# A change to a kernel

A Trainium2 kernel in raw Bass. Each change is traced through the code before it is run; then its result is given, and at the end why.

## The inputs

The reference program's inputs, by name, type and shape:

~~~text
x: float32 [4, 1024, 256]
cond_1024: float32 [4, 256]
ctx_1024: float32 [4, 77, 256]
mask_BxS2_bf1: bool [4, 77]
mask_SxS_bk0: bool [1024, 1024]
L0_xcond_adaLN_W: float32 [256, 2304]
L0_xcond_adaLN_b: float32 [2304]
L0_xcond_norm1_w: float32 [256]
L0_xcond_qkv_W: float32 [256, 768]
L0_xcond_attn_out_W: float32 [256, 256]
L0_xcond_normc_w: float32 [256]
L0_xcond_cq_W: float32 [256, 256]
L0_xcond_ck_W: float32 [256, 256]
L0_xcond_cv_W: float32 [256, 256]
L0_xcond_co_W: float32 [256, 256]
L0_xcond_norm2_w: float32 [256]
L0_xcond_mlp_W1: float32 [256, 1024]
L0_xcond_mlp_b1: float32 [1024]
L0_xcond_mlp_W2: float32 [1024, 256]
L0_xcond_mlp_b2: float32 [256]
L1_xcond_ln_gamma: float32 [256]
L1_xcond_ln_beta: float32 [256]
L1_xcond_Wq: float32 [256, 256]
L1_xcond_Wk: float32 [256, 256]
L1_xcond_Wv: float32 [256, 256]
L1_xcond_router_W: float32 [768, 3]
L1_xcond_router_b: float32 [3]
L1_xcond_e_w1: float32 [3, 768, 512]
L1_xcond_e_b1: float32 [3, 512]
L1_xcond_e_w2: float32 [3, 512, 256]
L1_xcond_e_b2: float32 [3, 256]
L1_xcond_gate_w1: float32 [768, 256]
L1_xcond_gate_b1: float32 [256]
L1_xcond_gate_w2: float32 [256, 256]
L1_xcond_gate_b2: float32 [256]
L1_xcond_out_w: float32 [256, 256]
L1_xcond_out_b: float32 [256]
L2_xcond_W_mod: float32 [256, 1536]
L2_xcond_b_mod: float32 [1536]
L2_xcond_W_qkv: float32 [256, 768]
L2_xcond_b_qkv: float32 [768]
L2_xcond_W_proj: float32 [256, 256]
L2_xcond_b_proj: float32 [256]
L2_xcond_W_qc: float32 [256, 256]
L2_xcond_b_qc: float32 [256]
L2_xcond_W_kvc: float32 [256, 512]
L2_xcond_b_kvc: float32 [512]
L2_xcond_W_cproj: float32 [256, 256]
L2_xcond_b_cproj: float32 [256]
L2_xcond_W_mlp1: float32 [256, 1024]
L2_xcond_b_mlp1: float32 [1024]
L2_xcond_W_mlp2: float32 [1024, 256]
L2_xcond_b_mlp2: float32 [256]
L3_xcond_Wq: float32 [256, 256]
L3_xcond_bq: float32 [256]
L3_xcond_Wkv: float32 [256, 512]
L3_xcond_bkv: float32 [512]
L3_xcond_Wp: float32 [256, 256]
L3_xcond_bp: float32 [256]
L3_xcond_Wss_q: float32 [256, 512]
L3_xcond_bss_q: float32 [512]
L3_xcond_Wss_kv: float32 [256, 512]
L3_xcond_bss_kv: float32 [512]
~~~

## The kernel

This version passes the check below. Parts that the changes do not touch are left out, as marked.

~~~python
from contextlib import ExitStack
import numpy as np
import concourse.bass as bass
from concourse import mybir
F32 = mybir.dt.float32
BF16 = mybir.dt.bfloat16
FP8 = mybir.dt.float8e4
U8 = mybir.dt.uint8
ALU = mybir.AluOpType
ACT = mybir.ActivationFunctionType
AX = mybir.AxisListType
P = 128
NB, SEQ, D = 4, 1024, 256
NT = SEQ // P
KT = D // P
H, HD = 16, 16
HG = 4
NG = H // HG
HALF = 512
NH = SEQ // HALF
NC = 77
CTX = NB * NC
MLP = 4 * D
MT_ = MLP // P
E3, RH = 3, 512
RT = RH // P
ROPE_N = SEQ // 2
SCALE = 1.0 / float(np.sqrt(HD))
SCALE1 = float(D) ** -0.5
Q_PARTS = [0, 0, 0, 1, 1, 2]
K_PARTS = [0, 1, 2, 0, 1, 0]
MASK_ROW = len(Q_PARTS) * HD
MAX_ROW = MASK_ROW + 1
ROWS = MAX_ROW + 3
LIVE = 2
LIVE_W = NT // LIVE
PACE, PACE_FEW = 0.84, 0.8
MASKED = -float(2 ** 100)
MOD0, MOD2, MODQ, MODK = 0, 9 * D, 15 * D, 17 * D
MODN = 19 * D
LN_EPS = [1e-5, 1e-5, 1e-5, 1e-5, 1e-6, 1e-6, 1e-6, 1e-5]
POOL_IDENT, POOL_AKV, POOL_WROT, POOL_CTX, POOL_ZERO = 1, 2, 3, 7, 9
MASK_TILES = [f"mask_{t}" for t in range(NT)]
PE_PREP = ["cond_T"] + MASK_TILES + ["few_sum", "mod_a", "mod_b", "mod_T", "ctx_T", "kc", "l1_kv", "wq_T", "l1_a", "vc_0", "vc_1", "vc_2"]
DVE_PREP = (["zeros", "cond_T"] + [m for t in range(NT) for m in (f"mask_bf_{t}", f"mask_{t}")]
            + ["few_rows", "few", "mod_a", "mod_b", "mod_T", "ab", "ctx_stats", "ctx_rows", "ctx_T", "kc", "kc_high", "kc_rest", "kc_middle", "kc_parts",
               "l1_kv", "wq_T", "l1_a", "vc_0", "vc_1", "vc_2", "mask_row_f", "mask_row", "v_ones"])
def pixart_kernel(nc, io):
    ctx = ExitStack()
    with ctx:
        ctx.enter_context(nc.allow_non_contiguous_dma(reason="vectors by feature, a few hundred elements each"))
        def sb(name, shape, dt=F32):
            return ctx.enter_context(nc.sbuf_tensor(name, shape, dt))
        def sem(name):
            return ctx.enter_context(nc.semaphore(name))
        X = sb("x_tok", [P, NB * NT, D])
        XN = sb("xn_tok", [P, NT, D])
        XT = sb("x_T", [P, KT, SEQ])
        BIG = sb("big", [P, 16384])
        PR = sb("probs", [P, 2, HG, SEQ])
        V = sb("v_self", [P, NT, H, 32])
        W = sb("weights", [P, 4096])
        MM = sb("mask_T", [P, NT, SEQ], FP8)
        VG = sb("v_group", [P, NT, HG, 32])
        OT = sb("o_T", [P, SEQ])
        WG = sb("w_gated", [P, KT, D])
        GATE = sb("gate_bc", [P, D])
        BIASB = sb("bias_bc", [P, D])
        BV = sb("bias_v_bc", [P, D])
        NHLF = sb("eps_tile", [P, NT])
        ident = sb("ident", [P, P])
        identb = sb("ident_b", [P, P], BF16)
        bigI = sb("ident_masked", [P, P], BF16)
        MODC = sb("mod_cols", [P, MODN // P, NB])
        AB = sb("ln_affine", [P, 8, KT, 2, NB])
        LNW = sb("ln_weights", [P, 5, KT])
        QB = sb("q_bias", [P, 8, KT])
        B1 = sb("mlp_b1", [P, 2, MT_])
        ST = sb("bn_stats", [P, NT, 6])
        MV = sb("mean_var", [P, NT, 2])
        RS = sb("rstd", [P, NT])
        MHALF = sb("minus_half", [P, NT])
        NMP = sb("max_halves", [P, HG, NT, NH])
        NM = sb("row_max", [P, H, NT])
        NMT = sb("row_max_T", [P, P])
        NMR = sb("row_max_rest", [P, P])
        NMB = sb("row_max_parts", [P, 3, P], BF16)
        REC = sb("recip", [P, NT, HG])
        condT = sb("cond_T", [P, KT, NB])
        csT = sb("silu_cond_T", [P, KT, NB])
        A1 = sb("l1_scores_w", [P, KT, NB, NC + E3])
        V1T = sb("l1_v_T", [P, KT, NB, NC])
        NMK = sb("ring_marks", [P, 2])
        AKV = sb("l3_kv_scale", [P, KT, NB])
        NMG = sb("group_max", [P, HG * NT])
        CST = sb("ctx_stats", [NC, NB, 6])
        CMV = sb("ctx_mean_var", [NC, NB, 2])
        MARK = sb("settled", [P, 136], BF16)
        CRS = sb("ctx_rstd", [NC, 2, NB])
        PS = ctx.enter_context(nc.psum_tensor("ps", [P, 8, HALF], F32))
        PSB = PS[:, :, :].bitcast(BF16)
        bigb = BIG[:, :].bitcast(BF16)
        QS = bigb[:, 0:16384].rearrange("p (h n) -> p h n", h=H)
        KS = bigb[:, 16384:32768].rearrange("p (h n) -> p h n", h=H)
        HT = BIG[:, 0:8192].rearrange("p (m n) -> p m n", m=MT_)
        W1 = BIG[:, 8192:10240].rearrange("p (k m) -> p k m", k=KT)
        W2 = BIG[:, 10240:12288].rearrange("p (k m) -> p k m", k=MT_)
        GATEM, BIASM = BIG[:, 12288:12544], BIG[:, 12544:12800]
        KC = BIG[:, 12800:13824].bitcast(BF16)[0:ROWS].rearrange("p (h n) -> p h n", h=H)
        VC = BIG[:, 13824:14336].rearrange("p (h d) -> p h d", h=H)
        prf = PR[:, :, :, :].rearrange("p a b c -> p (a b c)")
        QKP = prf[:, 0:6144].bitcast(BF16).rearrange("p (a t n) -> p a t n", a=3, t=4)
        FR = prf[:, 6144:7168].rearrange("p (a n) -> p a n", a=2)
        RR = prf[:, 7168:8192].rearrange("p (a n) -> p a n", a=2)
        T12 = OT[:, :].rearrange("p (a n) -> p a n", a=2)
        Wqkv = W[:, 0:1536].rearrange("p (k m) -> p k m", k=KT)
        Wrot = W[:, 1536:2560].rearrange("p (k m) -> p k m", k=KT)
        Wo = W[:, 2560:3072].rearrange("p (k m) -> p k m", k=KT)
        Wcq = W[:, 3072:3584].rearrange("p (k m) -> p k m", k=KT)
        Wco = W[:, 3584:4096].rearrange("p (k m) -> p k m", k=KT)
        xnf = XN[:, :, :].rearrange("p a b -> p (a b)")
        COS, SIN = xnf[:, 0:ROPE_N], xnf[:, ROPE_N:2 * ROPE_N]
        MWB = BIG[:, 0:KT * MODN].rearrange("p (k m) -> p k m", k=KT)
        MBIAS = BIG[0:NB, 9728:9728 + MODN]
        MROW = prf[0:NB, 0:MODN]
        KCW = prf[:, 4864:4864 + 3072].rearrange("p (l k m) -> p l k m", l=3, k=KT)
        vf = V[:, :, :, :].rearrange("p a b c -> p (a b c)")
        BV3 = prf[:, 7936:8192]
        CTK = vf[0:NC, 0:3072].rearrange("p (v b m) -> p v b m", v=3, b=NB)
        condR = vf[0:NB, 3072:3072 + D]
        CXT = xnf[:, 0:3 * KT * CTX].rearrange("p (v k n) -> p v k n", v=3, k=KT)
        xtf = XT[:, :, :].rearrange("p a b -> p (a b)")
        W1K = xtf[:, 0:512].rearrange("p (k m) -> p k m", k=KT)
        W1V = xtf[:, 512:1024].rearrange("p (k m) -> p k m", k=KT)
        W1Q = xtf[:, 1024:1536].rearrange("p (k m) -> p k m", k=KT)
        W1QT = xtf[:, 1536:2048].rearrange("p (k m) -> p k m", k=KT)
        KCF = BIG[:, 0:3072].rearrange("p (l k b n) -> p l k b n", l=3, k=KT, b=NB)
        KCR = BIG[:, 3072:6144].rearrange("p (l k b n) -> p l k b n", l=3, k=KT, b=NB)
        KCP = BIG[:, 6144:10752].bitcast(BF16).rearrange("p (a l k b n) -> p a l k b n", a=3, l=3, k=KT, b=NB)
        VCS = BIG[:, 10752:12800].rearrange("p (b h d) -> p b h d", b=NB, h=H)
        K1T = OT[:, 0:KT * CTX].rearrange("p (k n) -> p k n", k=KT)
        MKB = WG[:, :, :].rearrange("p a b -> p (a b)").bitcast(BF16)[:, 0:SEQ]
        MKU = xnf.bitcast(U8).rearrange("p (t n) -> p t n", t=NT)
        MRU = GATE[0:NB, 0:32].bitcast(U8)[:, 0:NC]
        MRF = BIASB[0:NB, 0:P]
        MRB = NMR[0:NB, 0:64].bitcast(BF16)
        MRZ = NMT[0:NB, 0:64].bitcast(BF16)
        FEW_T, FEW_D, FEW_Q = NMP[:, 0], NMP[:, 1, :, 0], NMP[:, 2, 0, 0:1]
        FEW = NMP[0:1, 3, 0, 0:1].bitcast(mybir.dt.int32)
        HE = BIG[:, 0:8192].rearrange("p (a r n) -> p a r n", a=2, r=RT)
        GT = BIG[:, 8192:10240].rearrange("p (r n) -> p r n", r=KT)
        ROU = BIG[:, 10240:12288].rearrange("p (t m) -> p t m", t=NT)
        PX = BIG[:, 12288:12288 + 640].rearrange("p (t n) -> p t n", t=NT)
        PT = BIG[:, 12928:13952]
        TG = BIG[:, 13952:14976].rearrange("p (a n) -> p a n", a=2)
        YG = BIG[:, 14976:16000].rearrange("p (a n) -> p a n", a=2)
        EW1 = prf[:, 0:6144].rearrange("p (k e m) -> p k e m", k=4, e=E3)
        GW1 = prf[:, 6144:7680].rearrange("p (k m) -> p k m", k=6)
        EW1A = vf[:, 0:3072].rearrange("p (k e m) -> p k e m", k=KT, e=E3)
        EW2 = W[:, 0:3072].rearrange("p (k m) -> p k m", k=E3 * RT)
        GW2 = W[:, 3072:3584].rearrange("p (k m) -> p k m", k=KT)
        OW = W[:, 3584:4096].rearrange("p (k m) -> p k m", k=KT)
        VE = vf[0:NC, 0:1796]
        mmf = MM[:, :, :].rearrange("p a b -> p (a b)").bitcast(F32)
        V1B = mmf[:, 0:KT * NC].rearrange("p (k n) -> p k n", k=KT)
        ANC = mmf[:, 160:160 + 14 * NB].rearrange("p (m b) -> p m b", m=14)
        ANB = mmf[:, 224:238]
        RWT = mmf[:, 240:240 + 6 * E3].rearrange("p (k e) -> p k e", k=6)
        RB = mmf[:, 260:263]
        RAC = mmf[:, 264:264 + NB * E3].rearrange("p (b e) -> p b e", b=NB)
        RL = mmf[:, 280:280 + NT * E3].rearrange("p (t e) -> p t e", t=NT)
        RM = mmf[:, 304:304 + NT]
        RP = mmf[:, 312:312 + NT * E3].rearrange("p (t e) -> p t e", t=NT)
        NX1 = mmf[:, 336:336 + NT]
        SX1 = mmf[:, 344:344 + NT]
        SR1 = mmf[:, 352:352 + NT]
        B2T = mmf[:, 360:360 + KT * E3].rearrange("p (k e) -> p k e", k=KT)
        B2O = mmf[0:E3, 368:368 + D]
        OBB = mmf[0:E3, 624:624 + D]
        GB2 = mmf[0:1, 880:880 + D]
        ONE = mmf[0:1, 1136:1136 + P]
        PTR = OT[0:E3, :]
        QKd = nc.dram_tensor("qk_parts", [3, 2 * D, SEQ], BF16, kind="Internal").ap()
        KCd = nc.dram_tensor("kc_parts", [3, 3, D, NB * P], BF16, kind="Internal").ap()
        VCd = nc.dram_tensor("vc_rows", [3, NB, P, H * 32], F32, kind="Internal").ap()
        MODd = nc.dram_tensor("mod_rows", [NB, MODN], F32, kind="Internal").ap()
        MKd = nc.dram_tensor("mask_rows", [2, NB, P], BF16, kind="Internal").ap()
        def sems(prefix, names):
            return [sem(prefix + n) for n in names.split()]
        x_in, cond_in, modw_in, ctx_in, l1w_in, const_in, small_in = sems("", "x_in cond_in mod_w_in ctx_in l1_w_in const_in small_in")
        mask_in = sems("mask_in_", "first second")
        maskrow_in, kc_out, vc_out, mod_out, mrow_out = sems("", "mask_row_in kc_out vc_out mod_out mask_row_out")
        pe_prep, dve_prep, pool_prep, act_prep, pool_go = sems("", "pe_prep dve_prep pool_prep act_prep ctx_mean_var")
        w_in = [sem(f"w_in{l}") for l in range(4)]
        ln_st, ln_mv, ln_ep, ln_rs, ln_norm, ln_tp, ln_xt_a, ln_xt_d = sems("ln_", "stats mean_var eps rstd rows turned xT_act xT_dve")
        qk_ps, qk_t, qk_f, qk_h, qk_r, qk_m, qk_l, qk_out, cq_out = sems("qk_", "ps products full high rest middle low out cross_out")
        cs_in, krow_in, cst_a, cst_b = sems("", "cos_sin_in const_rows_in cross_stack0_in cross_stack1_in")
        stack_in = [sem(f"stack_in{g}") for g in range(NG)]
        v_ps, v_sb, vg_in, ring_full, ring_free = sems("", "v_ps v_rows v_group_in ring_full ring_free")
        nm_done, nmt_sb, nm_p1, nm_p2, nm_p3, nm_p4, nm_in = sems("nm_", "done turned high rest middle low in")
        st_full, ex_done, pv_done, acc_out, rec_done, at_done = sems("", "scores_T_full exp_done pv_done acc_out recip_done att_rows")
        c_full, c_free, c_nmT, c_nmt, c_p1, c_p2, c_p3, c_p4, c_nm_in = sems("c_", "max_full max_free nm_turned nm_sb nm_high nm_rest nm_middle nm_low nm_in")
        c_st, c_ex, c_pv, c_acc, c_tp, c_rec, c_at, kc_in = sems("c_", "scores_full exp_done pv_done acc_out turned recip att_rows kc_in")
        o_tp, o_xt_a, o_xt_d, o_ps, o_done = sems("o_", "turned xT_act xT_dve ps added")
        gate_in, bias_in, wg_done, bg_done, biased = sems("", "gate_in bias_in w_gated bias_gated biased")
        mg_in, mw_in, m_ps, m_h, m_ops, m_done, m_w2g, m_bg, m_biased = sems("m_", "gate_in w_in ps hidden out_ps added w2_gated bias_gated biased")
        v_zero, v_one, few_own = sems("", "v_zeroed v_ones few_differences")
        (e_v1b, e_ve, e_vesb, e_sc, e_mx, e_mxs, e_rl, e_px, e_sr, e_pxn, e_pt, e_ptsb, e_rt, e_r1, e_r2, e_r3, e_rex, e_r4, e_r5, e_rp, e_rpt, e_rptsb, e_hps, e_hsb, e_ops,
         e_ho, e_rot, e_rx_a, e_rx_d, e_fin, e_tg, e_yg, e_fd, e_pro, e_prd) = sems(
            "e_", "v_batch ve_ps ve_sb scores max max_scaled logits exp recip probs_n turned turned_sb router r_sum r_max r_shift r_exp r_den r_recip r_probs r_turned r_turned_sb "
            "hidden_ps hidden out_ps mixed mix_turned mixT_act mixT_dve fin_ps tanh gated added anchors_ps anchors")
        y_out = sem("y_out")
        mod_chunks = [(a, min(a + HALF, z)) for lo, z in ((MOD0, MOD2), (MOD2, MODQ), (MODQ, MODK), (MODK, MODN)) for a in range(lo, z, HALF)]
        places = [0, 0, 0]
        def settle(eng):
            e = 2 if eng is nc.scalar else 1 if eng is nc.vector else 0
            own, one = MARK[32 * e:32 * e + 1, places[e]:places[e] + 1], ident[32 * e:32 * e + 1, 0:1]
            places[e] += 1
            if eng is nc.scalar:
                eng.activation(own, one, ACT.Copy)
            elif eng is nc.vector:
                eng.memset(own, 0.0)
            else:
                eng.tensor_tensor(own, one, one, ALU.add)
        def at(names, name):
            return names.index(name) + 1
        def colview(ap):
            return ap.rearrange("(c p) -> p c", p=P)
        def rowsview(ap):
            return ap.rearrange("(k p) m -> p k m", p=P)
        def bcast(ap, n=P):
            return ap.rearrange("(a m) -> a m", a=1).broadcast_to([n, ap.shape[0]])
        block = ctx.enter_context(nc.Block())
        L = ["L0_xcond_", "L1_xcond_", "L2_xcond_", "L3_xcond_"]
        L0, L1, L2, L3 = L
        def norm(l, b, i):
            return {0: 3 * b, 1: b + 12, 2: 3 * b + 16, 3: b + 28}[l] + i
        def selfs(l, b):
            return {0: b, 2: b + 4}[l]
        def crosses(l, b):
            return {0: b, 2: b + 4, 3: b + 8}[l]
        def outs(l, b, i):
            return {0: 2 * b, 2: 2 * b + 8, 3: b + 16}[l] + i
        def qsteps(l, b, i):
            return {0: 12 * b, 2: 12 * b + 48, 3: 4 * b + 96}[l] + 8 * i
        def krows(l, b, i):
            return 24 + b + 1 if l == 3 else {0: 0, 2: 12}[l] + 3 * b + 2 + i
        def mlps(l, b):
            return {0: b, 2: b + 4}[l]
        def gates(l, b, i):
            return {0: 2 * b, 2: b + 8}[l] + i
        def biases(l, b, i):
            return {2: 2 * b, 3: b + 8}[l] + i
        def key_tiles(few):
            return list(range(NT - LIVE, NT)) if few else list(range(NT))
        def weight(few):
            return LIVE_W if few else 1
        def max_uses(few):
            if few:
                return [("max", j, 2 * i, None) for j in range(HG) for i in range(NT // 2)]
            return [("max", j, qt, hf) for j in range(HG) for qt in range(NT) for hf in range(NH)]
        def ring_order(few, with_max, with_tail):
            units = max_uses(few) if with_max else []
            at = min(len(units), 3 if few else 8)
            return units[:at] + ([("tail",)] if with_tail else []) + units[at:] + ([("nm",)] if with_max else [])
        class Pace:
            def __init__(self, few, with_max, with_tail):
                self.order, self.done, self.work = ring_order(few, with_max, with_tail), 0, 0
                scores, pv = len(key_tiles(few)) * HG * NH * (2 if few else 1), len(key_tiles(few)) * NH * 4
                self.until = (scores + pv) * (PACE_FEW if few else PACE)
            def due(self, work):
                self.work += work
                upto = min(len(self.order), int(len(self.order) * self.work / self.until))
                ops, self.done = self.order[self.done:upto], max(upto, self.done)
                return ops
        class Ring:
            def __init__(self, start, few, banks=2):
                self.start, self.few, self.banks, self.used, self.n, self.back = start, few, banks, 0, 0, 1
            def count(self):
                return self.start + self.used
            def bank(self):
                return self.n % self.banks
            def use(self, op):
                if op[0] == "max":
                    self.used += weight(self.few)
                    self.n += 1
                    self.back = weight(self.few) * (self.banks - 1)
                else:
                    self.used += 2
                    self.back = 1
        PRO_BANKS = 4
        MAXN = HG * NT * NH
        PRO = MAXN + 2
        BODY = MAXN + 2 + 2
        RINGN = PRO + (BODY - 2) + 2 * BODY + 2 + 2
        def ring_at(s, g):
            if isinstance(g, int) and g == 0:
                return s * RINGN + PRO
            return s * RINGN + PRO + (BODY - 2) + (g - 1) * BODY
        @block.sync
        def _(sp):
            sp.dma_start(condR, io["cond_1024"]).then_inc(cond_in, 16)
            sp.dma_start(ident[:, :], io["ident"]).then_inc(const_in, 16)
            for t in range(0, NT, 4):
                sp.dma_start(MKU[:, t:t + 4, :], io["self_mask"][t * P:(t + 4) * P, :].rearrange("(t p) k -> p t k", p=P)).then_inc(mask_in[t // 4], 16)
            sp.dma_start(MWB[:, :, MOD0:MOD2], rowsview(io[L0 + "adaLN_W"])).then_inc(modw_in, 16)
            sp.dma_start(MWB[:, :, MOD2:MODQ], rowsview(io[L2 + "W_mod"])).then_inc(modw_in, 16)
            sp.dma_start(MWB[:, :, MODQ:MODK], rowsview(io[L3 + "Wss_q"])).then_inc(modw_in, 16)
            sp.dma_start(MWB[:, :, MODK:MODN], rowsview(io[L3 + "Wss_kv"])).then_inc(modw_in, 16)
            for a, z, n in ((MOD0, MOD2, L0 + "adaLN_b"), (MOD2, MODQ, L2 + "b_mod"), (MODQ, MODK, L3 + "bss_q"), (MODK, MODN, L3 + "bss_kv")):
                sp.dma_start(MBIAS[:, a:z], bcast(io[n], NB)).then_inc(modw_in, 16)
            sp.dma_start(CTK[:, 0], io["ctx_1024"].rearrange("b s d -> s b d")).then_inc(ctx_in, 16)
            for i, n in enumerate((L0 + "norm1_w", L0 + "normc_w", L0 + "norm2_w", L1 + "ln_gamma", L1 + "ln_beta")):
                sp.dma_start(LNW[:, i, :], colview(io[n])).then_inc(small_in, 16)
            for i, ap in enumerate((io[L2 + "b_qkv"][0:D], io[L2 + "b_qkv"][D:2 * D], io[L2 + "b_qc"], io[L3 + "bq"], io[L2 + "b_kvc"][0:D], io[L3 + "bkv"][0:D])):
                sp.dma_start(QB[:, i, :], colview(ap)).then_inc(small_in, 16)
            sp.dma_start(B1[:, 0, :], colview(io[L0 + "mlp_b1"])).then_inc(small_in, 16)
            sp.dma_start(B1[:, 1, :], colview(io[L2 + "b_mlp1"])).then_inc(small_in, 16)
            sp.dma_start(BV[:, :], bcast(io[L2 + "b_kvc"][D:2 * D])).then_inc(small_in, 16)
            sp.dma_start(BV3, bcast(io[L3 + "bkv"][D:2 * D])).then_inc(small_in, 16)
            sp.dma_start(MRU, io["cross_mask"]).then_inc(maskrow_in, 16)
            sp.dma_start(KCW[:, 0, :, 0:D], rowsview(io[L0 + "ck_W"])).then_inc(ctx_in, 16)
            sp.dma_start(KCW[:, 0, :, D:2 * D], rowsview(io[L0 + "cv_W"])).then_inc(ctx_in, 16)
            sp.dma_start(KCW[:, 1], rowsview(io[L2 + "W_kvc"])).then_inc(ctx_in, 16)
            sp.dma_start(KCW[:, 2], rowsview(io[L3 + "Wkv"])).then_inc(ctx_in, 16)
            for w, n in ((W1K, "Wk"), (W1V, "Wv"), (W1Q, "Wq")):
                sp.dma_start(w, rowsview(io[L1 + n])).then_inc(l1w_in, 16)
            for b in range(NB):
                sp.dma_start(A1[:, :, b, NC:NC + E3], rowsview(io[L1 + "router_W"][0:D, :])).then_inc(l1w_in, 16)
            for b in range(NB):
                sp.dma_start(X[:, b * NT:(b + 1) * NT, :], io["x"][b].rearrange("(t p) d -> p t d", p=P)).then_inc(x_in, 16)
            sp.dma_start(Wqkv, rowsview(io[L0 + "qkv_W"])).then_inc(w_in[0], 16)
            for w, n in ((Wo, "attn_out_W"), (Wcq, "cq_W"), (Wco, "co_W")):
                sp.dma_start(w, rowsview(io[L0 + n])).then_inc(w_in[0], 16)
            sp.wait_ge(dve_prep, at(DVE_PREP, "mod_b"))
            sp.dma_start(MODd, MROW).then_inc(mod_out, 16)
            sp.wait_ge(dve_prep, at(DVE_PREP, "kc_parts"))
            for a in range(3):
                for l in range(3):
                    sp.dma_start(KCd[a, l].rearrange("(k p) n -> p k n", p=P), KCP[:, a, l].rearrange("p k b n -> p k (b n)")).then_inc(kc_out, 16)
            for l in range(3):
                sp.wait_ge(dve_prep, at(DVE_PREP, f"vc_{l}"))
                sp.dma_start(VCd[l].rearrange("b p n -> p b n"), VCS.rearrange("p b h d -> p b (h d)")).then_inc(vc_out, 16)
            sp.wait_ge(dve_prep, at(DVE_PREP, "mask_row"))
            sp.dma_start(MKd[0], MRB).then_inc(mrow_out, 16)
            sp.dma_start(MKd[1], MRZ).then_inc(mrow_out, 16)
            sp.wait_ge(mod_out, 16)
            sp.wait_ge(kc_out, 9 * 16)
            sp.wait_ge(vc_out, 3 * 16)
            sp.wait_ge(mrow_out, 2 * 16)
            sp.wait_ge(pe_prep, len(PE_PREP))
            sp.wait_ge(dve_prep, len(DVE_PREP))
            def load_gate(l, b, chunk, dst, done):
                base = {0: MOD0, 2: MOD2}[l]
                sp.dma_start(dst[:, :], MODd[bass.ds(b, 1), base + chunk * D:base + (chunk + 1) * D].broadcast_to([P, D])).then_inc(done, 16)
            def self_dma(l, b):
                s, n = selfs(l, b), norm(l, b, 0)
                sp.wait_ge(ln_tp, 2 * n + 2)
                if l == 0:
                    sp.dma_start(COS, io["cos"]).then_inc(cs_in, 16)
                    sp.dma_start(SIN, io["sin"]).then_inc(cs_in, 16)
                load_gate(l, b, 2, GATE, gate_in)
                if l == 2:
                    sp.dma_start(BIASB[:, :], bcast(io[L2 + "b_proj"])).then_inc(bias_in, 16)
                sp.dma_start(QS[MASK_ROW:ROWS], io["q_rows"].rearrange("r (h n) -> r h n", h=H)).then_inc(krow_in, 16)
                sp.dma_start(KS[MASK_ROW:ROWS], io["k_rows"].rearrange("r (h n) -> r h n", h=H)).then_inc(krow_in, 16)
                for tile in range(4):
                    sp.wait_ge(qk_l, qsteps(l, b, 0) + 2 * tile + 2)
                    sp.dma_start(QKd[:, tile * P:(tile + 1) * P, :].rearrange("a p n -> p a n"), QKP[:, :, tile, :]).then_inc(qk_out, 16)
                    if tile % 2 == 0:
                        continue
                    sp.wait_ge(qk_out, s * 64 + 16 * tile + 16)
                    for g in (tile - 1, tile):
                        for r in range(6):
                            for st, part, f0 in ((QS, Q_PARTS[r], (tile - 1) * P), (KS, K_PARTS[r], tile * P)):
                                src = QKd[part, f0 + (g % 2) * 64:f0 + (g % 2) * 64 + 64, :].rearrange("(h d) n -> d h n", d=HD)
                                sp.dma_start(st[r * HD:(r + 1) * HD, g * HG:(g + 1) * HG, :], src).then_inc(stack_in[g], 16)
                for g in range(NG):
                    sp.wait_ge(nm_p4, s * NG + g + 1)
                    for a in range(3):
                        sp.dma_start(QS[MAX_ROW + a:MAX_ROW + a + 1, g * HG:(g + 1) * HG, :].rearrange("p h (t n) -> p (h t) n", n=P),
                                     NMB[0:HG * NT, a, :]).then_inc(nm_in, 16)
            def cross_dma(l, b):
                c, n = crosses(l, b), norm(l, b, 0 if l == 3 else 1)
# ... lines 385 to 446 left out
        def _(pe):
            def mm(out, lhsT, rhs, first=True, last=True):
                return pe.matmul(out, lhsT, rhs, start=first, stop=last)
# ... lines 450 to 515 left out
            def norm_pe(n):
                for t in range(NT):
                    pe.wait_ge(ln_norm, n * 8 + t + 1)
                    for ft in range(KT):
                        last = pe.transpose(PS[:, ft * 2 + t // 4, (t % 4) * P:(t % 4 + 1) * P], XN[:, t, ft * P:(ft + 1) * P], ident[:, :])
                    if t % 4 == 3:
                        last.then_inc(ln_tp, 1)
            def project_pe(n, tiles, free, f0):
                for i, (w, col, rot) in enumerate(tiles):
                    for hf in range(NH):
                        st = 2 * i + hf
                        if i == 0:
# ... lines 528 to 556 left out
            def attend_pe(l, s, few):
                masked = l == 0
                tiles, w = key_tiles(few), weight(few)
                def max_scores(h, qt, hf, bank):
                    k0, n = ((NT - LIVE) * P, LIVE * P) if few else (hf * HALF, HALF)
                    for i in range(HALF // n):
                        q = slice((qt + i) * P, (qt + i + 1) * P)
                        last = mm(PS[:, bank, i * n:(i + 1) * n], QS[0:MASK_ROW, h, q].rearrange("p a n -> p (a n)"),
                                  KS[0:MASK_ROW, h, k0:k0 + n].rearrange("p a n -> p (a n)"), True, not masked)
                        if masked:
                            for m in range(n // P):
                                last = mm(PS[:, bank, i * n + m * P:i * n + (m + 1) * P], MM[:, k0 // P + m, q], bigI[:, :], False, m == n // P - 1)
                    last.then_inc(ring_full, w)
                def ring_op(op, ring, g):
                    if op[0] == "max":
                        pe.wait_ge(ring_free, ring.count() - ring.back)
                        max_scores(bass.ds(g * HG + op[1], 1), op[2], op[3], ring.bank())
# ... lines 574 to 583 left out
                def pv(g, i, hf, peeled0):
                    if hf == 0:
                        pe.wait_ge(ex_done, (s * NG + g) * 32 + (4 * i + 4) * w)
                    if i == 0 and hf == 0:
                        pe.wait_ge(vg_in, s * NG + g + 1)
                        if not peeled0:
                            pe.wait_ge(acc_out, s * NG + g)
                    for j in range(HG):
                        last = mm(PS[32 * j:32 * j + 32, 6 + hf, :], VG[:, tiles[i], j, :], PR[:, i % 2, j, hf * HALF:(hf + 1) * HALF], i == 0, i == len(tiles) - 1)
                    if hf:
                        last.then_inc(pv_done, w)
                def body(g, with_max, with_tail, peeled0=False):
                    ring = Ring(ring_at(s, g), few)
                    pace = Pace(few, with_max, with_tail)
                    if with_max:
                        wait_stack(g + 1)
                    def turn(work):
                        for op in pace.due(work):
                            ring_op(op, ring, g - 1 if op[0] == "tail" else g + 1)
                    pe.wait_ge(nm_in, (s * NG + g + 1) * 48)
                    for k in range(len(tiles) * HG):
                        i, j = k // HG, k % HG
                        kt = tiles[i]
                        if k >= 2 or not peeled0:
                            pe.wait_ge(ex_done, (s * NG + g) * 32 + (k - 1) * w)
                        h = g * HG + j
                        for hf in range(NH):
                            last = mm(PS[:, 2 + 2 * (k % 2) + hf, :], KS[0:ROWS, bass.ds(h, 1), kt * P:(kt + 1) * P].rearrange("p a n -> p (a n)"),
                                      QS[0:ROWS, bass.ds(h, 1), hf * HALF:(hf + 1) * HALF].rearrange("p a n -> p (a n)"), True, not masked)
# ... lines 613 to 616 left out
                            turn(2 if few else 1)
                        if j in (1, 2) and i >= 1:
                            pv(g, i - 1, j - 1, peeled0)
                            turn(HG)
                    for hf in range(NH):
                        pv(g, len(tiles) - 1, hf, peeled0)
                        turn(HG)
                    assert pace.done == len(pace.order)
                def wait_stack(g):
                    if isinstance(g, int):
                        pe.wait_ge(stack_in[g], (s + 1) * 192)
                    else:
                        for i in range(NG):
                            pe.wait_ge(stack_in[i], (s + 1) * 192)
# ... lines 631 to 643 left out
                ring = Ring(ring_at(s, NG - 1) + 2, few)
                ring_op(("tail",), ring, NG - 1)
            def out_pe(l, b, i, att_sem, att_val, w, gated):
                o = outs(l, b, i)
# ... lines 648 to 663 left out
            def cross_pe(l, b):
# ... lines 665 to 681 left out
                def pv(g):
                    pe.wait_ge(c_ex, c * H + 4 * g + 4)
                    if g:
                        pe.wait_ge(c_acc, c * NG + g)
                    for hf in range(NH):
                        for j in range(HG):
                            last = mm(PS[32 * j:32 * j + 32, 6 + hf, :], VC[:, g * HG + j, :], PR[:, g % 2, j, hf * HALF:(hf + 1) * HALF])
                    last.then_inc(c_pv, 1)
                def tail(g):
                    pe.wait_ge(c_acc, c * NG + g + 1)
                    if g:
                        pe.wait_ge(c_at, c * 8 + 2 * g)
                    for qt in range(NT):
                        last = pe.transpose(PS[:, qt // 4, (qt % 4) * P:(qt % 4 + 1) * P], OT[:, qt * P:(qt + 1) * P], ident[:, :])
                    last.then_inc(c_tp, 1)
                for h in range(H):
                    if h >= 2:
                        pe.wait_ge(c_ex, c * H + h - 1)
                    for hf in range(NH):
                        last = mm(PS[:, 2 + 2 * (h % 2) + hf, :], KC[0:ROWS, h, :], QS[0:ROWS, h, hf * HALF:(hf + 1) * HALF])
                    last.then_inc(c_st, 1)
                    if h >= 5 and h % 4 == 1:
                        pv(h // 4 - 1)
                    if h >= 7 and h % 4 == 3:
                        tail(h // 4 - 1)
                pv(NG - 1)
                tail(NG - 1)
            def mlp_pe(l, b):
                m_, n = mlps(l, b), norm(l, b, 2)
                pe.wait_ge(mw_in, (m_ + 1) * 32)
                for i in range(MT_ * NH):
                    m, hf = i // 2, i % 2
                    if i < 2:
# ... lines 715 to 728 left out
            def layer02_pe(l, b):
                norm_pe(norm(l, b, 0))
                self_pe(l, b)
                out_pe(l, b, 0, at_done, (selfs(l, b) + 1) * 8, WG, gates(l, b, 0))
                norm_pe(norm(l, b, 1))
                cross_pe(l, b)
                out_pe(l, b, 1, c_at, (crosses(l, b) + 1) * 8, WG if l == 0 else Wco, gates(l, b, 1) if l == 0 else None)
                norm_pe(norm(l, b, 2))
                mlp_pe(l, b)
# ... lines 738 to 781 left out
                def hidden(q, w, col):
                    hf = q % 2
                    if q >= 4:
                        pe.wait_ge(e_hsb, b * 28 + q - 3)
                    for kt in range(KT):
                        mm(PS[:, 4 + q % 4, :], w(kt), XT[:, kt, hf * HALF:(hf + 1) * HALF], kt == 0, False)
                    mm(PS[:, 4 + q % 4, :], VE[:, col:col + P], PT[0:NC, hf * HALF:(hf + 1) * HALF], False, True).then_inc(e_hps, 1)
                def expert_out(e):
                    pe.wait_ge(e_hsb, b * 28 + 4 + 8 * e + 8)
                    for t in range(NT):
                        o = e * NT + t
                        if o >= 4:
                            pe.wait_ge(e_ho, b * 24 + o - 3)
                        for r in range(RT):
                            last = mm(PS[:, o % 4, 0:D], HE[:, e % 2, r, t * P:(t + 1) * P], EW2[:, e * RT + r, :], r == 0, r == RT - 1)
                        last.then_inc(e_ops, 1)
# ... lines 798 to 845 left out
        def _(dve):
            def step(ins, name):
                ins.then_inc(dve_prep, 1)
                assert done.append(name) is None and DVE_PREP[len(done) - 1] == name, name
            def wait(name):
                dve.wait_ge(dve_prep, at(DVE_PREP, name))
            done = []
            dve.memset(CRS[:, :, :], 0.0)
            dve.memset(MRZ, 0.0)
# ... lines 855 to 857 left out
            for t in range(NT):
# ... lines 859 to 863 left out
                wait(f"mask_bf_{t}")
                dve.tensor_reduce(FEW_T[:, t, 0:1], MKB[:, 0:(NT - LIVE) * P], AX.X, ALU.min)
                dve.tensor_reduce(FEW_T[:, t, 1:2], MKB[:, (NT - LIVE) * P:], AX.X, ALU.min)
                dve.wait_ge(pe_prep, at(PE_PREP, f"mask_{t}"))
                for i in range(2):
# ... lines 869 to 872 left out
            dve.wait_ge(few_own, 1)
            step(dve.tensor_reduce(FEW_Q, FEW_D, AX.X, ALU.min), "few_rows")
            dve.wait_ge(pe_prep, at(PE_PREP, "few_sum"))
            step(dve.tensor_scalar(FEW, PS[0:1, 7, 0:1], -2.0, 1.0 - P, ALU.mult, ALU.add), "few")
# ... lines 877 to 887 left out
            for n, scale, shift in ((0, MOD0 + D, MOD0), (1, MOD0 + 4 * D, MOD0 + 3 * D), (2, MOD0 + 7 * D, MOD0 + 6 * D), (3, None, None),
                                    (4, MOD2 + D, MOD2), (5, None, None), (6, MOD2 + 4 * D, MOD2 + 3 * D), (7, MODQ, MODQ + D)):
                for kt in range(KT):
                    A, B = AB[:, n, kt, 0, :], AB[:, n, kt, 1, :]
# ... lines 892 to 977 left out
            step(dve.memset(V[:, :, :, HD:HD + 1], 1.0), "v_ones")
            assert len(done) == len(DVE_PREP)
            few_dve = dve.value_load(FEW)
            def norm_dve(n, b, ln, x_sem, x_val):
# ... lines 982 to 994 left out
                for t in range(NT):
                    dve.tensor_scalar(XN[:, t, :], x[:, t, :], MV[:, t, 0:1], RS[:, t:t + 1], ALU.subtract, ALU.mult).then_inc(ln_norm, 1)
                for hf in range(NH):
                    dve.wait_ge(ln_tp, n * 2 + hf + 1)
                    dve.tensor_scalar(XT[:, 1, hf * HALF:(hf + 1) * HALF], PS[:, 2 + hf, :], AB[:, ln, 1, 0, bass.ds(b, 1)], AB[:, ln, 1, 1, bass.ds(b, 1)],
                                      ALU.mult, ALU.add).then_inc(ln_xt_d, 1)
            def parts_dve(q0, st, steps):
                if 1 <= st <= steps:
                    k = st - 1
                    if k >= 2:
                        dve.wait_ge(qk_l, q0 + k - 1)
                    dve.wait_ge(qk_h, q0 + k + 1)
                    dve.tensor_tensor(RR[:, k % 2, :], FR[:, k % 2, :], QKP[:, 0, k // 2, (k % 2) * HALF:(k % 2 + 1) * HALF], ALU.subtract).then_inc(qk_r, 1)
                if 2 <= st <= steps + 1:
                    k = st - 2
                    dve.wait_ge(qk_m, q0 + k + 1)
                    dve.tensor_tensor(QKP[:, 2, k // 2, (k % 2) * HALF:(k % 2 + 1) * HALF], RR[:, k % 2, :], QKP[:, 1, k // 2, (k % 2) * HALF:(k % 2 + 1) * HALF],
                                      ALU.subtract).then_inc(qk_l, 1)
            def self_dve(l, b):
# ... lines 1014 to 1016 left out
                for st in range(10):
                    if l == 0 and st < 8:
                        bank = 4 + 2 * (st % 2)
                        dve.wait_ge(qk_ps, q0 + st + 1)
# ... lines 1021 to 1043 left out
            def attend_dve(s, few):
                def ring_op(op, ring, g):
                    if op[0] == "max":
                        _, j, qt, hf = op
                        w = weight(few)
                        dve.wait_ge(ring_full, ring.count() + w)
                        if few:
                            last = dve.tensor_reduce(NMP[:, j, qt:qt + 2, 0], PS[:, ring.bank(), :].rearrange("p (t n) -> p t n", t=2), AX.X, ALU.max, negate=True)
                        else:
                            last = dve.tensor_reduce(NMP[:, j, qt, hf:hf + 1], PS[:, ring.bank(), :], AX.X, ALU.max, negate=True)
                        last.then_inc(ring_free, w)
                        if op == max_uses(few)[-1]:
                            dve.wait_ge(ring_free, ring.count() + w)
                            dve.tensor_tensor(NMG[:, :], NMP[:, :, :, 0].rearrange("p j t -> p (j t)"), NMP[:, :, :, 0 if few else 1].rearrange("p j t -> p (j t)"), ALU.min).then_inc(nm_done, 1)
                    elif op[0] == "nm":
                        dve.wait_ge(ring_full, ring.count() + 2)
# ... lines 1060 to 1062 left out
                    else:
                        dve.wait_ge(ring_full, ring.count() + 2)
                        for hf in range(NH):
                            src = PS[:, hf, :].rearrange("p (t j m) -> p t j m", t=4, j=HG)
                            dve.reciprocal(REC[:, hf * 4:hf * 4 + 4, :], src[:, :, :, HD]).then_inc(rec_done, 1)
# ... lines 1068 to 1077 left out
                def run(g, with_max, with_tail):
                    ring = Ring(ring_at(s, g), few)
                    for op in ring_order(few, with_max, with_tail):
                        ring_op(op, ring, g - 1 if op[0] == "tail" else g + 1)
                ring = Ring(s * RINGN, few, PRO_BANKS)
                for op in max_uses(few) + [("nm",)]:
# ... lines 1084 to 1087 left out
                run(NG - 1, False, True)
                ring_op(("tail",), Ring(ring_at(s, NG - 1) + 2, few), NG - 1)
            def out_dve(l, b, i, biased_i, stats=True):
                o = outs(l, b, i)
                for hf in range(NH):
                    dve.wait_ge(o_tp, o * 2 + hf + 1)
                    dve.tensor_copy(XT[:, 1, hf * HALF:(hf + 1) * HALF], PS[:, 2 + hf, :]).then_inc(o_xt_d, 1)
                if biased_i is not None:
                    dve.wait_ge(biased, biased_i + 1)
                for k in range(4):
                    dve.wait_ge(o_ps, o * 4 + k + 1)
                    x = X[:, bass.ds(b * NT + 2 * k, 2), :].rearrange("p a d -> p (a d)")
                    dve.tensor_tensor(x, PS[:, 4 + k, :], x, ALU.add).then_inc(o_done, 1)
                    if stats and k:
                        pair_stats(o, b, k - 1)
                if stats:
                    pair_stats(o, b, 3).then_inc(ln_st, 1)
            def pair_stats(o, b, k):
                dve.wait_ge(o_done, o * 4 + k + 1)
                settle(dve)
                for t in (2 * k, 2 * k + 1):
                    last = dve.bn_stats(ST[:, t, :], X[:, bass.ds(b * NT + t, 1), :].rearrange("p a d -> p (a d)"))
                return last
            def cross_dve(l, b):
# ... lines 1112 to 1114 left out
                for r in range(16):
                    g, qt = r // 8 * 2, r % 8
                    dve.wait_ge(c_full, c * 16 + r + 1)
                    dve.tensor_reduce(NM[:, g * HG:(g + 2) * HG, qt].rearrange("p (a j) -> p a j", a=2), PS[:, r % 2 * 2:r % 2 * 2 + 2, 0:HG * NC].rearrange("p a (j n) -> p a j n", j=HG),
                                      AX.X, ALU.max, negate=True).then_inc(c_free, 1)
                dve.wait_ge(c_nmT, c + 1)
                dve.tensor_copy(NMT[:, :], PS[:, 0, 0:P]).then_inc(c_nmt, 1)
                for g in range(NG):
# ... lines 1123 to 1126 left out
                    dve.wait_ge(c_tp, c * NG + g + 1)
                    for hf in range(NH):
                        src = PS[:, hf, :].rearrange("p (t j m) -> p t j m", t=4, j=HG)
                        dve.reciprocal(REC[:, hf * 4:hf * 4 + 4, :], src[:, :, :, HD]).then_inc(c_rec, 1)
# ... lines 1131 to 1137 left out
            def mlp_dve(l, b):
                m_ = mlps(l, b)
                dve.wait_ge(m_biased, m_ + 1)
                for k in range(4):
                    dve.wait_ge(m_ops, m_ * 4 + k + 1)
                    x = X[:, bass.ds(b * NT + 2 * k, 2), :].rearrange("p a d -> p (a d)")
                    dve.tensor_tensor(x, PS[:, k, :], x, ALU.add).then_inc(m_done, 1)
            def layer02_dve(l, b, x_sem, x_val):
                norm_dve(norm(l, b, 0), b, 0 if l == 0 else 4, x_sem, x_val)
                self_dve(l, b)
                out_dve(l, b, 0, biases(l, b, 0) if l == 2 else None)
                norm_dve(norm(l, b, 1), b, 1 if l == 0 else 5, None, None)
                cross_dve(l, b)
                out_dve(l, b, 1, biases(l, b, 1) if l == 2 else None)
                norm_dve(norm(l, b, 2), b, 2 if l == 0 else 6, None, None)
                mlp_dve(l, b)
            dve.wait_ge(dve_prep, len(DVE_PREP))
            with dve.Fori(0, NB) as b:
                layer02_dve(0, b, x_in, NB * 16)
# ... lines 1157 to 1163 left out
            def layer1_dve(b):
# ... lines 1165 to 1168 left out
                for i in range(2):
                    ps = PS[:, i, 0:320].rearrange("p (t n) -> p t n", n=80)
                    dve.tensor_tensor(RL[:, i * 4:(i + 1) * 4, :], ps[:, :, NC:NC + E3], RAC[:, bass.ds(b, 1), :].broadcast_to([P, 4, E3]), ALU.add).then_inc(e_rl, 1)
                    dve.tensor_reduce(NX1[:, i * 4:(i + 1) * 4], ps[:, :, 0:NC], AX.X, ALU.max, negate=True).then_inc(e_mx, 1)
                dve.wait_ge(e_mx, b * 2 + 2)
                dve.tensor_scalar(SR1, NX1, SCALE1, None, ALU.mult).then_inc(e_mxs, 1)
# ... lines 1175 to 1181 left out
                dve.wait_ge(e_r1, b + 1)
                dve.tensor_reduce(RM, RL, AX.X, ALU.max, negate=True).then_inc(e_r2, 1)
                dve.wait_ge(e_r2, b + 1)
                bc = RM.rearrange("p (t a) -> p t a", a=1).broadcast_to([P, NT, E3])
# ... lines 1186 to 1194 left out
                for e in range(E3):
                    for t in range(NT):
# ... lines 1197 to 1200 left out
                        else:
                            dve.wait_ge(e_ho, b * 24 + o - NT + 1)
                            dve.scalar_tensor_tensor(ROU[:, t, :], PS[:, o % 4, 0:D], RP[:, t, e:e + 1], ROU[:, t, :], ALU.mult, ALU.add).then_inc(e_ho, 1)
                for hf in range(NH):
                    dve.wait_ge(e_rot, b * 2 + hf + 1)
                    dve.tensor_copy(XT[:, 1, hf * HALF:(hf + 1) * HALF], PS[:, 2 + hf, :]).then_inc(e_rx_d, 1)
# ... lines 1207 to 1226 left out
        def _(act):
            def copy(out, in_):
                return act.activation(out, in_, ACT.Copy)
            act.wait_ge(dve_prep, at(DVE_PREP, "cond_T"))
            act.activation(csT[:, :, :], condT[:, :, :], ACT.Silu).then_inc(act_prep, 1)
            def norm_act(n, b, ln):
                for hf in range(NH):
                    act.wait_ge(ln_tp, n * 2 + hf + 1)
                    settle(act)
                    act.activation(XT[:, 0, hf * HALF:(hf + 1) * HALF], PS[:, hf, :], ACT.Identity, bias=AB[:, ln, 0, 1, bass.ds(b, 1)],
                                   scale=AB[:, ln, 0, 0, bass.ds(b, 1)]).then_inc(ln_xt_a, 1)
# ... lines 1238 to 1254 left out
            def self_act(l, b):
                s = selfs(l, b)
                parts_act(qsteps(l, b, 0), 8, None if l == 0 else [QB[:, a, m:m + 1] for m in range(KT) for a in range(2)])
                act.preload_act_table(ACT.Exp)
                if l == 0:
                    with act.If(few_act == 1):
                        attend_act(s, True)
                    with act.Else():
                        attend_act(s, False)
                else:
                    attend_act(s, False)
            def attend_act(s, few):
                w = weight(few)
                def evacuate(g):
                    act.wait_ge(pv_done, (s * NG + g) * 8 + 8)
                    copy(OT[:, :].rearrange("p (a n) -> p a n", a=2), PS[:, 6:8, :]).then_inc(acc_out, 1)
                def body(g, peeled0=False):
                    for k in range(len(key_tiles(few)) * HG):
                        i, j = k // HG, k % HG
                        act.wait_ge(st_full, (s * NG + g) * 32 + (k + 1) * w)
                        if j == 0 and (i >= 2 or not peeled0):
                            act.wait_ge(pv_done, (s * NG + g) * 8 + (i - 1) * w)
                        act.activation(PR[:, i % 2, j, :].rearrange("p (a n) -> p a n", a=2), PS[:, 2 + 2 * (k % 2):4 + 2 * (k % 2), :], ACT.Exp, scale=SCALE).then_inc(ex_done, w)
                        if k == 1 and not peeled0:
                            evacuate(g - 1)
                body(0, True)
# ... lines 1281 to 1283 left out
            def out_act(l, b, i):
                o = outs(l, b, i)
                for hf in range(NH):
                    act.wait_ge(o_tp, o * 2 + hf + 1)
                    copy(XT[:, 0, hf * HALF:(hf + 1) * HALF], PS[:, hf, :]).then_inc(o_xt_a, 1)
            def cross_act(l, b):
                c = crosses(l, b)
                parts_act(qsteps(l, b, 0 if l == 3 else 1), 4, [0.0, 0.0] if l == 0 else [QB[:, 2 if l == 2 else 3, m:m + 1] for m in range(KT)])
                for h in range(H):
                    g = h // 4
                    act.wait_ge(c_st, c * H + h + 1)
                    if g >= 2 and h % 4 == 0:
                        act.wait_ge(c_pv, c * NG + g - 1)
                    act.activation(PR[:, g % 2, h % 4, :].rearrange("p (a n) -> p a n", a=2), PS[:, 2 + 2 * (h % 2):4 + 2 * (h % 2), :], ACT.Exp, scale=SCALE).then_inc(c_ex, 1)
            def mlp_act(l, b):
                m_ = mlps(l, b)
                for i in range(MT_ * NH):
                    m, hf = i // 2, i % 2
                    act.wait_ge(m_ps, m_ * 16 + i + 1)
                    act.activation(HT[:, m, hf * HALF:(hf + 1) * HALF], PS[:, 4 + i % 4, :], ACT.Gelu_apprx_tanh, bias=B1[:, 0 if l == 0 else 1, m:m + 1]).then_inc(m_h, 1)
            def layer02_act(l, b):
                norm_act(norm(l, b, 0), b, 0 if l == 0 else 4)
                self_act(l, b)
                out_act(l, b, 0)
                norm_act(norm(l, b, 1), b, 1 if l == 0 else 5)
                cross_act(l, b)
                out_act(l, b, 1)
                norm_act(norm(l, b, 2), b, 2 if l == 0 else 6)
                mlp_act(l, b)
            act.wait_ge(dve_prep, len(DVE_PREP))
            few_act = act.value_load(FEW)
            with act.Fori(0, NB) as b:
                layer02_act(0, b)
            act.wait_ge(e_prd, 4)
            def layer1_act(b):
# ... lines 1319 to 1331 left out
                for q in range(28):
# ... lines 1333 to 1340 left out
                    act.activation(dst, PS[:, 4 + q % 4, :], ACT.Silu, bias=ANC[:, m, bass.ds(b, 1)]).then_inc(e_hsb, 1)
                for hf in range(NH):
                    act.wait_ge(e_rot, b * 2 + hf + 1)
                    copy(XT[:, 0, hf * HALF:(hf + 1) * HALF], PS[:, hf, :]).then_inc(e_rx_a, 1)
# ... lines 1345 to 1359 left out
        def _(pool):
# ... lines 1361 to 1385 left out
            def norm_pool(n, ln):
                pool.wait_ge(ln_mv, n + 1)
                settle(pool)
                pool.tensor_scalar(NHLF[:, :], MV[:, :, 1], LN_EPS[ln], 0.0, ALU.add, ALU.add).then_inc(ln_ep, 1)
                pool.wait_ge(ln_ep, n + 1)
                settle(pool)
                pool.tensor_tensor(RS[:, :], NHLF[:, :], MHALF[:, :], ALU.pow).then_inc(ln_rs, 1)
            def add_bias(b, n, bias, done):
                pool.wait_ge(ln_norm, n * 8 + 8)
                settle(pool)
                x = X[:, bass.ts(b, NT), :]
                pool.tensor_tensor(x, x, bias[:, :].rearrange("p (a d) -> p a d", a=1).broadcast_to([P, NT, D]), ALU.add).then_inc(done, 1)
            def gate_weights(gi, w):
                pool.wait_ge(gate_in, (gi + 1) * 16)
                settle(pool)
                pool.tensor_tensor(WG[:, :, :], w, GATE[:, :].rearrange("p (a d) -> p a d", a=1).broadcast_to([P, KT, D]), ALU.mult).then_inc(wg_done, 1)
# ... lines 1402 to 1423 left out
                def group(g, peeled0=False):
                    if peeled0:
                        pool.wait_ge(v_sb, s * 4 + 4)
                    else:
                        pool.wait_ge(pv_done, (s * NG + g) * 8)
                    settle(pool)
                    pool.tensor_copy(VG[:, :, :, :].rearrange("p t j d -> p t (j d)"), V[:, :, bass.ds(g * HG, HG), :].rearrange("p t j d -> p t (j d)")).then_inc(vg_in, 1)
# ... lines 1431 to 1437 left out
            def cross_pool(l, b):
                c, n = crosses(l, b), norm(l, b, 0 if l == 3 else 1)
                if l == 0:
                    gate_weights(gates(l, b, 1), Wco)
                else:
                    bi = biases(l, b, 0 if l == 3 else 1)
                    pool.wait_ge(bias_in, (bi + 1) * 16)
                    add_bias(b, n, BIASB, biased)
                max_parts(NMT, P, None, c, c_nmt, c_p1, c_p2, c_p3, c_p4)
            def mlp_pool(l, b):
                m_, n = mlps(l, b), norm(l, b, 2)
                pool.wait_ge(mg_in, (m_ + 1) * 32)
                settle(pool)
                pool.tensor_tensor(BIASM[:, :], BIASM[:, :], GATEM[:, :], ALU.mult).then_inc(m_bg, 1)
                pool.wait_ge(mw_in, (m_ + 1) * 32)
                settle(pool)
                pool.tensor_tensor(W2, W2, GATEM[:, :].rearrange("p (a d) -> p a d", a=1).broadcast_to([P, MT_, D]), ALU.mult).then_inc(m_w2g, 1)
                pool.wait_ge(m_bg, m_ + 1)
                add_bias(b, n, BIASM, m_biased)
            def layer02_pool(l, b):
                norm_pool(norm(l, b, 0), 0 if l == 0 else 4)
                self_pool(l, b)
                norm_pool(norm(l, b, 1), 1 if l == 0 else 5)
                cross_pool(l, b)
                norm_pool(norm(l, b, 2), 2 if l == 0 else 6)
                mlp_pool(l, b)
            pool.wait_ge(dve_prep, len(DVE_PREP))
            with pool.Fori(0, NB) as b:
                layer02_pool(0, b)
# ... lines 1467 to 1476 left out
def kernel(**inputs):
# ... lines 1478 to 1493 left out
    arrays["cos"] = np.ascontiguousarray(np.tile(np.cos(emb), (P // HD, 1)), np.float32)
    arrays["sin"] = np.ascontiguousarray(np.tile(np.sin(emb), (P // HD, 1)), np.float32)
# ... lines 1496 to 1500 left out
    io = {n: nc.dram_tensor(f"in_{n}", a.shape, mybir.dt.from_np(a.dtype), kind="ExternalInput").ap() for n, a in arrays.items()}
    io["y"] = nc.dram_tensor("out_y", (NB, SEQ, D), F32, kind="ExternalOutput").ap()
# ... lines 1503 to 1506 left out
~~~

## The check

Each version is built for the chip and then run in the instruction-level simulator with its race detector on. The run must end, and the outputs must be finite and agree with the reference within bounds. A version can fail by a data race, a semaphore race, a deadlock, NaN or inf, wrong values, a read of memory that it has not written, or a refusal by the build. The simulator fills memory that was never written with NaN and refuses most reads of bytes that still belong to an earlier tile.

## Change 1, to the kernel above

~~~diff
--- before.py
+++ after.py
@@ -266,12 +266,16 @@
         class Pace:
             def __init__(self, few, with_max, with_tail):
                 self.order, self.done, self.work = ring_order(few, with_max, with_tail), 0, 0
+                cost = [4 if op[0] == "tail" else 1 for op in self.order]
+                self.before = [sum(cost[:i + 1]) / sum(cost) if cost[i] == 1 else sum(cost[:i]) / sum(cost) for i in range(len(cost))]
                 scores, pv = len(key_tiles(few)) * HG * NH * (2 if few else 1), len(key_tiles(few)) * NH * 4
                 self.until = (scores + pv) * (PACE_FEW if few else PACE)
             def due(self, work):
                 self.work += work
-                upto = min(len(self.order), int(len(self.order) * self.work / self.until))
-                ops, self.done = self.order[self.done:upto], max(upto, self.done)
+                upto = self.done
+                while upto < len(self.order) and self.before[upto] <= self.work / self.until + 1e-9:
+                    upto += 1
+                ops, self.done = self.order[self.done:upto], upto
                 return ops
         class Ring:
             def __init__(self, start, few, banks=2):
~~~

### Trace

1. The diff has two edits, both in `Pace`. In `__init__`, each op gets a cost, 4 for `tail` and 1 for the others. `before[i]` is the inclusive cost share for cost-1 ops and the exclusive share for `tail`. In `due`, an op is issued once `before[upto] <= work/until + 1e-9`, instead of by `int(len*work/until)`. Order, counts, semaphores and shapes are unchanged. What moves is where in PE's stream the ring ops (`ring_full`/`ring_free`, low PS banks) fall among scores (banks 2..5) and pv (banks 6, 7).

2. Does the closing `assert pace.done == len(pace.order)` still hold? For eight tiles, scores are 8\*4\*2 = 64 and pv is 8\*2\*4 = 64, so work ends at 128 and `until` is 107.52. The final ratio is 1.19. For few, work is 32+16 = 48 and `until` is 38.4, giving 1.25. No `before` exceeds 1, so every op is issued. That closes the assert.

3. Does DVE still agree on ring slots? DVE walks `ring_order(...)` itself and PE issues slices of the same `self.order`. `Ring.use` counts stay equal on both sides, so `ring.count()` and `ring.bank()` agree. The sequence is intact; only PE's interleaving changed.

4. What must PE have issued before a tail? The tail of g-1 transposes OT. ACT writes OT in `evacuate(g)`: `copy(OT..., PS[:, 6:8, :]).then_inc(acc_out, 1)`. In `body(g)`, ACT calls it under `if k == 1 and not peeled0`, after `act.wait_ge(st_full, (s * NG + g) * 32 + (k + 1) * w)` for k=0 and then k=1. So `acc_out` for g-1 needs PE's scores k=0 and k=1 of the same body g, both hf.

5. PE's attend tail branch in `ring_op` is left out (574-583), so its wait cannot be quoted. The data it needs is fixed by the printed evacuation and by the tail's purpose. The printed cross twin has `pe.wait_ge(c_acc, c * NG + g + 1)` before its transpose of OT. DVE's printed tail branch reads reciprocals from banks 0 and 1 after `ring_full`. A correct tail must therefore wait for `acc_out`.

6. Middle bodies, eight tiles, max and tail: the order is 8 max, tail, 56 max, nm, so costs sum to 64+4+1 = 69. The tail's `before` is 8/69 = 0.116, which needs work 12.47, so it is issued at work 13. The hf loop adds 1 per half, so this is k=6, hf=0. Scores k=0 and k=1 are already out; ACT can evacuate. This case is safe. The old point was 9/66 of 107.52, at work 15.

7. Middle bodies, few: the order is 3 max, tail, 13 max, nm, with costs 16+4+1 = 21. The tail's `before` is 3/21 = 0.1429, which needs work 5.49. Work goes 2 (k=0, hf=0), 4 (k=0, hf=1), 6 (k=1, hf=0). At 6 the ratio is 0.156, so the tail is issued before score k=1's second half. The old rule needed upto 4, hence work 8.53, so it came at work 10, k=2. Now `st_full` cannot reach the k=1 value while PE waits.

8. Last body: DVE's `run(NG - 1, False, True)` shows the order is only `[("tail",)]`. Cost is [4], and `before[0]` is the sum of an empty slice over 4, which is 0. The first `turn` is at k=0, hf=0: 0 <= 1/107.52 (few: 2/38.4). The tail is issued there, before the second half of score k=0. The old rule held it until work 108, far past k=1.

9. Can anything release that wait? PE sits in the tail for group 2's `acc_out`. ACT in body(3) sits at k=0 on `st_full`, whose next increment comes from PE score matmuls queued behind the tail. DVE waits for the tail's `ring_full`. The count from earlier bodies is short by exactly this evacuation. PE's instruction stream is in order; the Trainium skill's PSUM page lets only LDWEIGHTS move ahead of in-flight matmuls. Nothing breaks the cycle.

10. Body 0 has no tail. Its maxes come slightly later or earlier (1/65 of the work each), gated by `ring_free` from a DVE that depends on no score in this body. That place holds.

11. Weighing: the last body stalls on every schedule, few or not, and the few path already stalls in its first body with a tail. An unseen tail without the `acc_out` wait would not stall here, but it would transpose OT before `evacuate(g - 1)` has written it. The forecast is a hang.

Verdict before the run: it deadlocks (chance of passing: 3 in 100).

### Result

The version deadlocked.

~~~text
DeadlockException: Deadlock detected!
simulate(): machine quiescent with 31 timeline(s) still parked — deadlock:
  core 0 I-10330: parked on SemWait { wait: SyncWait { sync_type: semaphore, id: 151, ant_name: Some("ring_full"), wait_mode: sem_ge_reg, wait_value: None, wait_reg: Some("DVE_tmp_10327") }, receive_overhead_ns: 7 }
  core 0 I-14199: parked on SemWait { wait: SyncWait { sync_type: semaphore, id: 160, ant_name: Some("scores_T_full"), wait_mode: sem_ge_reg, wait_value: None, wait_reg: Some("Activation_tmp_14197") }, receive_overhead_ns: 4 }
  core 0 I-1573: parked on SemWait { wait: SyncWait { sync_type: semaphore, id: 163, ant_name: Some("acc_out"), wait_mode: sem_ge_reg, wait_value: None, wait_reg: Some("PE_tmp_1570") }, receive_overhead_ns: 29 }
[cut]
~~~

## Trying a fix

Steps 7 to 9 found this: PE I-1573 waits on `acc_out`, Activation I-14199 on `scores_T_full`, DVE I-10330 on `ring_full`. The printed part names no body; the rest is cut. A tail must stay behind score k=1; gating `due` covers every body.

~~~diff
--- before.py
+++ after.py
@@ -271,8 +271,10 @@
                 scores, pv = len(key_tiles(few)) * HG * NH * (2 if few else 1), len(key_tiles(few)) * NH * 4
                 self.until = (scores + pv) * (PACE_FEW if few else PACE)
+                self.evacuated = 2 * NH * (2 if few else 1)
             def due(self, work):
                 self.work += work
                 upto = self.done
-                while upto < len(self.order) and self.before[upto] <= self.work / self.until + 1e-9:
+                while (upto < len(self.order) and self.before[upto] <= self.work / self.until + 1e-9
+                       and (self.order[upto][0] != "tail" or self.work > self.evacuated)):
                     upto += 1
                 ops, self.done = self.order[self.done:upto], upto
~~~

Scores k=0 and k=1 make work 4, or 8 for few. The strict test puts an early tail at k=2, work 5 or 10, so ACT can reach `evacuate`. Order, ring counts and the closing assert hold, and the eight-tile middle tail stays at work 13. The last body's tail still moves far ahead of its old place, so a left-out wait is the risk; the middle bodies already issue theirs early, which makes that risk small. Chance of passing: 90 in 100.

The patched version passed the check.

The run confirms that the message's cycle is gone; it was not run on a chip. This cures the fault; it gives up only the earliest tail places, and in a few middle body the tail is back at work 10. False in the forecast: "stays at work 13". Work is 12 after k=5, then `pv(g, i - 1, j - 1, peeled0)` and `turn(HG)` release that tail at 16.

## Why change 1 failed

A PE wait must not precede, in PE's stream, the matmuls that its awaited increment needs. The rule comes from the code: `evacuate(g - 1)` stands under `if k == 1`. Before the change `int(len(self.order) * self.work / self.until)` protected it, with the tail at work 108 in an eight-tile last body and 10 in a few middle body. Matmuls stay in program order, so a chip would hang too (not run).

The trace in hindsight. Steps 7 and 8 decided it, with steps 4 and 9. False in step 6: "it is issued at work 13", "k=6, hf=0" and "at work 15". Both rules release at work 16, after pv(g, 0, 0) and its `turn(HG)`. The body is still safe. False in step 10: "slightly later or earlier". With 65 ops of cost 1 both rules compare (i+1)/65 with work/until, so the points are the same apart from the 1e-9. Step 5 inferred the left-out tail wait from cross_pe. PE's parking on `acc_out` supports it: the only printed wait of PE on `acc_out`, in pv(g, 0, 0), comes after score k=5, whose `ex_done` wait already needs ACT past its evacuation at k=1. PE's last-body order was read from DVE's `run(NG - 1, False, True)`, its own call being left out. The few middle-body stall of step 7 fits the code; the message does not single it out, and the patched version removes it.

To carry over. When a pacing rule moves an op that waits on another engine, find the earliest point it can now be issued in each body, including the one where it is the only op, and check that everything its awaited increment needs from that queue is already issued there.
